# DLRM tower kernel: pair sums of the turned blocks merged into one wide accumulation per PSUM quadrant, with the side-bank hand-offs and the pacing of the first gathers reworked

A Trainium2 kernel in raw Bass, reviewed for correctness before it was run.

## The reference

~~~python
import numpy as np
import jax
import jax.numpy as jnp
def _softmax(x, axis=-1):
    return jax.nn.softmax(x, axis=axis)
def _gelu(x):
    return jax.nn.gelu(x, approximate=True)
def _silu(x):
    return jax.nn.silu(x)
def _sigmoid(x):
    return jax.nn.sigmoid(x)
def _layernorm(x, axis=-1, eps=1e-05):
    m = jnp.mean(x, axis=axis, keepdims=True)
    v = jnp.var(x, axis=axis, keepdims=True)
    return (x - m) / jnp.sqrt(v + eps)
def _scatter_add(tgt, idx, src, axis=0):
    return tgt.at[idx].add(src)
def _segment_sum(src, seg, n):
    return jax.ops.segment_sum(src, seg, n)
kernel_name = 'mk_dlrm_tower_d1_rec_r8_303dd6'
def setup_inputs(seed: int=0):
    np.random.seed(seed)
    _w = jnp.asarray
    def _rec_inputs():
        import jax
        import jax.numpy as jnp
        _tk = jax.random.key(seed)
        dense_ctx = jax.random.normal(jax.random.fold_in(_tk, 190), (1024, 16), jnp.float32)
        ids = jnp.stack([jax.random.randint(jax.random.fold_in(_tk, 200 + f), (1024,), 0, v, jnp.int32) for f, v in enumerate([12500, 125000, 1000, 12500, 12500, 125000, 12500, 125000, 1000, 1000, 1000, 1000, 1250, 1000, 1250, 12500, 1250, 1000, 12500, 1250, 12500, 12500, 1250, 1000, 1250, 1250, 1000, 1000, 1000, 1000, 1000, 1000])], axis=1)
        tbl_0 = 0.05 * jax.random.normal(jax.random.fold_in(_tk, 500 + 0), (12500, 64), jnp.float32)
        tbl_1 = 0.05 * jax.random.normal(jax.random.fold_in(_tk, 500 + 1), (125000, 64), jnp.float32)
        tbl_2 = 0.05 * jax.random.normal(jax.random.fold_in(_tk, 500 + 2), (1000, 64), jnp.float32)
        tbl_3 = 0.05 * jax.random.normal(jax.random.fold_in(_tk, 500 + 3), (12500, 64), jnp.float32)
        tbl_4 = 0.05 * jax.random.normal(jax.random.fold_in(_tk, 500 + 4), (12500, 64), jnp.float32)
        tbl_5 = 0.05 * jax.random.normal(jax.random.fold_in(_tk, 500 + 5), (125000, 64), jnp.float32)
        tbl_6 = 0.05 * jax.random.normal(jax.random.fold_in(_tk, 500 + 6), (12500, 64), jnp.float32)
        tbl_7 = 0.05 * jax.random.normal(jax.random.fold_in(_tk, 500 + 7), (125000, 64), jnp.float32)
        tbl_8 = 0.05 * jax.random.normal(jax.random.fold_in(_tk, 500 + 8), (1000, 64), jnp.float32)
        tbl_9 = 0.05 * jax.random.normal(jax.random.fold_in(_tk, 500 + 9), (1000, 64), jnp.float32)
        tbl_10 = 0.05 * jax.random.normal(jax.random.fold_in(_tk, 500 + 10), (1000, 64), jnp.float32)
        tbl_11 = 0.05 * jax.random.normal(jax.random.fold_in(_tk, 500 + 11), (1000, 64), jnp.float32)
        tbl_12 = 0.05 * jax.random.normal(jax.random.fold_in(_tk, 500 + 12), (1250, 64), jnp.float32)
        tbl_13 = 0.05 * jax.random.normal(jax.random.fold_in(_tk, 500 + 13), (1000, 64), jnp.float32)
        tbl_14 = 0.05 * jax.random.normal(jax.random.fold_in(_tk, 500 + 14), (1250, 64), jnp.float32)
        tbl_15 = 0.05 * jax.random.normal(jax.random.fold_in(_tk, 500 + 15), (12500, 64), jnp.float32)
        tbl_16 = 0.05 * jax.random.normal(jax.random.fold_in(_tk, 500 + 16), (1250, 64), jnp.float32)
        tbl_17 = 0.05 * jax.random.normal(jax.random.fold_in(_tk, 500 + 17), (1000, 64), jnp.float32)
        tbl_18 = 0.05 * jax.random.normal(jax.random.fold_in(_tk, 500 + 18), (12500, 64), jnp.float32)
        tbl_19 = 0.05 * jax.random.normal(jax.random.fold_in(_tk, 500 + 19), (1250, 64), jnp.float32)
        tbl_20 = 0.05 * jax.random.normal(jax.random.fold_in(_tk, 500 + 20), (12500, 64), jnp.float32)
        tbl_21 = 0.05 * jax.random.normal(jax.random.fold_in(_tk, 500 + 21), (12500, 64), jnp.float32)
        tbl_22 = 0.05 * jax.random.normal(jax.random.fold_in(_tk, 500 + 22), (1250, 64), jnp.float32)
        tbl_23 = 0.05 * jax.random.normal(jax.random.fold_in(_tk, 500 + 23), (1000, 64), jnp.float32)
        tbl_24 = 0.05 * jax.random.normal(jax.random.fold_in(_tk, 500 + 24), (1250, 64), jnp.float32)
        tbl_25 = 0.05 * jax.random.normal(jax.random.fold_in(_tk, 500 + 25), (1250, 64), jnp.float32)
        tbl_26 = 0.05 * jax.random.normal(jax.random.fold_in(_tk, 500 + 26), (1000, 64), jnp.float32)
        tbl_27 = 0.05 * jax.random.normal(jax.random.fold_in(_tk, 500 + 27), (1000, 64), jnp.float32)
        tbl_28 = 0.05 * jax.random.normal(jax.random.fold_in(_tk, 500 + 28), (1000, 64), jnp.float32)
        tbl_29 = 0.05 * jax.random.normal(jax.random.fold_in(_tk, 500 + 29), (1000, 64), jnp.float32)
        tbl_30 = 0.05 * jax.random.normal(jax.random.fold_in(_tk, 500 + 30), (1000, 64), jnp.float32)
        tbl_31 = 0.05 * jax.random.normal(jax.random.fold_in(_tk, 500 + 31), (1000, 64), jnp.float32)
        _rk = jax.random.fold_in(_tk, 7)
        W_top1 = 0.0441942 * jax.random.normal(jax.random.fold_in(_tk, 801), (512, 512), jnp.float32)
        W_top2 = 0.0441942 * jax.random.normal(jax.random.fold_in(_tk, 802), (512, 256), jnp.float32)
        W_top3 = 0.0625 * jax.random.normal(jax.random.fold_in(_tk, 803), (256, 1), jnp.float32)
        b_top1 = jnp.zeros((512,), jnp.float32)
        b_top2 = jnp.zeros((256,), jnp.float32)
        return (dense_ctx, ids, tbl_0, tbl_1, tbl_2, tbl_3, tbl_4, tbl_5, tbl_6, tbl_7, tbl_8, tbl_9, tbl_10, tbl_11, tbl_12, tbl_13, tbl_14, tbl_15, tbl_16, tbl_17, tbl_18, tbl_19, tbl_20, tbl_21, tbl_22, tbl_23, tbl_24, tbl_25, tbl_26, tbl_27, tbl_28, tbl_29, tbl_30, tbl_31, W_top1, b_top1, W_top2, b_top2, W_top3)
    dense_ctx, ids, tbl_0, tbl_1, tbl_2, tbl_3, tbl_4, tbl_5, tbl_6, tbl_7, tbl_8, tbl_9, tbl_10, tbl_11, tbl_12, tbl_13, tbl_14, tbl_15, tbl_16, tbl_17, tbl_18, tbl_19, tbl_20, tbl_21, tbl_22, tbl_23, tbl_24, tbl_25, tbl_26, tbl_27, tbl_28, tbl_29, tbl_30, tbl_31, W_top1, b_top1, W_top2, b_top2, W_top3 = _rec_inputs()
    def _L0_rec_setup():
        import jax, jax.numpy as jnp
        import numpy as np
        B = 256
        NUM_FIELDS = 32
        EMBED = 64
        P = NUM_FIELDS * (NUM_FIELDS - 1) // 2
        _ROW, _COL = np.triu_indices(NUM_FIELDS, k=1)
        ROW_IDX = jnp.asarray(_ROW, dtype=jnp.int32)
        COL_IDX = jnp.asarray(_COL, dtype=jnp.int32)
        key = jax.random.key(seed)
        k1, k2 = jax.random.split(key)
        emb_inputs = jax.random.normal(k1, (B, NUM_FIELDS, EMBED), dtype=jnp.float32)
        fan_in = P * EMBED
        fan_out = EMBED
        std = float(np.sqrt(2.0 / (fan_in + fan_out)))
        kernel = jax.random.normal(k2, (EMBED, P, EMBED), dtype=jnp.float32) * std
        return {'emb_inputs': emb_inputs, 'kernel': kernel}
    _L0_rec_all = _L0_rec_setup()
    _L0_rec_in = {k: v for k, v in _L0_rec_all.items() if k in ('kernel',)}
    del _L0_rec_all
    return {'dense_ctx': dense_ctx, 'ids': ids, 'tbl_0': tbl_0, 'tbl_1': tbl_1, 'tbl_2': tbl_2, 'tbl_3': tbl_3, 'tbl_4': tbl_4, 'tbl_5': tbl_5, 'tbl_6': tbl_6, 'tbl_7': tbl_7, 'tbl_8': tbl_8, 'tbl_9': tbl_9, 'tbl_10': tbl_10, 'tbl_11': tbl_11, 'tbl_12': tbl_12, 'tbl_13': tbl_13, 'tbl_14': tbl_14, 'tbl_15': tbl_15, 'tbl_16': tbl_16, 'tbl_17': tbl_17, 'tbl_18': tbl_18, 'tbl_19': tbl_19, 'tbl_20': tbl_20, 'tbl_21': tbl_21, 'tbl_22': tbl_22, 'tbl_23': tbl_23, 'tbl_24': tbl_24, 'tbl_25': tbl_25, 'tbl_26': tbl_26, 'tbl_27': tbl_27, 'tbl_28': tbl_28, 'tbl_29': tbl_29, 'tbl_30': tbl_30, 'tbl_31': tbl_31, 'W_top1': W_top1, 'b_top1': b_top1, 'W_top2': W_top2, 'b_top2': b_top2, 'W_top3': W_top3, 'L0_rec_kernel': _L0_rec_in['kernel']}
def reference(dense_ctx, ids, tbl_0, tbl_1, tbl_2, tbl_3, tbl_4, tbl_5, tbl_6, tbl_7, tbl_8, tbl_9, tbl_10, tbl_11, tbl_12, tbl_13, tbl_14, tbl_15, tbl_16, tbl_17, tbl_18, tbl_19, tbl_20, tbl_21, tbl_22, tbl_23, tbl_24, tbl_25, tbl_26, tbl_27, tbl_28, tbl_29, tbl_30, tbl_31, W_top1, b_top1, W_top2, b_top2, W_top3, L0_rec_kernel):
    import jax
    import jax.numpy as jnp
    def _L0_rec_ref(emb_inputs, kernel):
        import jax, jax.numpy as jnp
        import numpy as np
        B = 256
        NUM_FIELDS = 32
        EMBED = 64
        P = NUM_FIELDS * (NUM_FIELDS - 1) // 2
        _ROW, _COL = np.triu_indices(NUM_FIELDS, k=1)
        ROW_IDX = jnp.asarray(_ROW, dtype=jnp.int32)
        COL_IDX = jnp.asarray(_COL, dtype=jnp.int32)
        p = emb_inputs[:, ROW_IDX]
        q = emb_inputs[:, COL_IDX]
        return jnp.einsum('bne,hne,bnh->bn', p, kernel, q)
    e = jnp.stack([tbl_0[ids[:, 0]], tbl_1[ids[:, 1]], tbl_2[ids[:, 2]], tbl_3[ids[:, 3]], tbl_4[ids[:, 4]], tbl_5[ids[:, 5]], tbl_6[ids[:, 6]], tbl_7[ids[:, 7]], tbl_8[ids[:, 8]], tbl_9[ids[:, 9]], tbl_10[ids[:, 10]], tbl_11[ids[:, 11]], tbl_12[ids[:, 12]], tbl_13[ids[:, 13]], tbl_14[ids[:, 14]], tbl_15[ids[:, 15]], tbl_16[ids[:, 16]], tbl_17[ids[:, 17]], tbl_18[ids[:, 18]], tbl_19[ids[:, 19]], tbl_20[ids[:, 20]], tbl_21[ids[:, 21]], tbl_22[ids[:, 22]], tbl_23[ids[:, 23]], tbl_24[ids[:, 24]], tbl_25[ids[:, 25]], tbl_26[ids[:, 26]], tbl_27[ids[:, 27]], tbl_28[ids[:, 28]], tbl_29[ids[:, 29]], tbl_30[ids[:, 30]], tbl_31[ids[:, 31]]], axis=1)
    z = _L0_rec_ref(e, L0_rec_kernel)
    z = z.reshape(z.shape[0], -1)
    h = jnp.concatenate([z, dense_ctx], axis=1)
    h = jnp.maximum(h @ W_top1 + b_top1, 0.0)
    h = jnp.maximum(h @ W_top2 + b_top2, 0.0)
    y = h @ W_top3
    return y
_drawn_inputs = setup_inputs
def setup_inputs(seed=0):
    import zlib
    import numpy as np
    out = dict(_drawn_inputs(seed))
    spreads = {'b_top1': (0.0, 0.1), 'b_top2': (0.0, 0.1)}
    factors = {'tbl_0': 8.0,
     'tbl_1': 8.0,
     'tbl_2': 8.0,
     'tbl_3': 8.0,
     'tbl_4': 8.0,
     'tbl_5': 8.0,
     'tbl_6': 8.0,
     'tbl_7': 8.0,
     'tbl_8': 8.0,
     'tbl_9': 8.0,
     'tbl_10': 8.0,
     'tbl_11': 8.0,
     'tbl_12': 8.0,
     'tbl_13': 8.0,
     'tbl_14': 8.0,
     'tbl_15': 8.0,
     'tbl_16': 8.0,
     'tbl_17': 8.0,
     'tbl_18': 8.0,
     'tbl_19': 8.0,
     'tbl_20': 8.0,
     'tbl_21': 8.0,
     'tbl_22': 8.0,
     'tbl_23': 8.0,
     'tbl_24': 8.0,
     'tbl_25': 8.0,
     'tbl_26': 8.0,
     'tbl_27': 8.0,
     'tbl_28': 8.0,
     'tbl_29': 8.0,
     'tbl_30': 8.0,
     'tbl_31': 8.0,
     'L0_rec_kernel': 8.0}
    for name, (base, spread) in spreads.items():
        noise = np.random.default_rng([zlib.crc32(name.encode()), seed]).standard_normal(out[name].shape)
        drawn = base * np.exp(spread * noise) if base else spread * noise
        out[name] = jnp.asarray(drawn.astype(out[name].dtype))
    for name, factor in factors.items():
        out[name] = (out[name] * factor).astype(out[name].dtype)
    return out
~~~

## The kernel before

This version passed the check below.

~~~python
from contextlib import ExitStack
import numpy as np
import concourse.bass as bass
from concourse import mybir
F32 = mybir.dt.float32
I32 = mybir.dt.int32
ALU = mybir.AluOpType
ACT = mybir.ActivationFunctionType
AX_X = mybir.AxisListType.X
P = 128
FIELDS = 32
EMBED = 64
BATCH = 1024
DENSE = 16
HID1, HID2 = 512, 256
TILES = BATCH // P
PAIRS = FIELDS * (FIELDS - 1) // 2
HALVES = 2
SLOTS = 8
BANK = SLOTS * EMBED
GROUPS = 4
GROUP = FIELDS // GROUPS
GROUP_PAIRS = GROUP // 2
def full(m, c):
    return [(m, SLOTS * c, SLOTS, 0)]
def ragged(a):
    m, i = GROUP_PAIRS * a, SLOTS * a
    return [(m + 1, i, 3, 0), (m + 2, i, 5, 3)], [(m, i, 1, 0), (m + 3, i, 7, 1)]
def plan_blocks():
    order = ["SS", "TSSTSS", "TSTTSTSTSS", "TSTTSTSTSTSTTT"]
    blocks = []
    for a in range(GROUPS):
        x, y = ragged(a)
        fulls = [full(GROUP_PAIRS * a + d, c) for d in range(GROUP_PAIRS) for c in range(a)]
        group = [*fulls[:2 * a], x, *fulls[2 * a:], y]
        if a == GROUPS - 1:
            group = [*fulls[:2 * a], x, *fulls[2 * a:3 * a], y, *fulls[3 * a:]]
        blocks += zip(group, [kind == "T" for kind in order[a]], strict=True)
    assert all(len(b) == 1 and b[0][2] == SLOTS for b, turned in blocks if turned)
    return blocks
PLAN = plan_blocks()
BLOCKS = [b for b, _ in PLAN]
TURNED = [t for _, t in PLAN]
NB = len(BLOCKS)
NT = sum(TURNED)
NS = NB - NT
T_INDEX = [sum(TURNED[:n]) for n in range(NB)]
S_INDEX = [n - T_INDEX[n] for n in range(NB)]
TURNED_AT = [n for n in range(NB) if TURNED[n]]
FIRST_PARTS = [(0, 4), (4, 6), (6, 8), (8, 10), (10, 12), (12, 14), (14, 16)]
PARTS = [(0, 8), (8, 12), (12, 16)]
def part_of(parts, n):
    return next(p for p, (_, stop) in enumerate(parts) if max(m for m, _, _, _ in BLOCKS[n]) < stop)
LOW = SLOTS // 2
ON_DVE = 4
USLOTS = 3
SRING = 5
TRING = 11
EMBS = 3
AHEAD = 8
def places(n):
    out = []
    for half in range(HALVES):
        for m, i0, w, at in BLOCKS[n]:
            out += [(half * SLOTS + at + d, i0 + d, 2 * m + half) for d in range(w) if i0 + d < 2 * m + half]
    return out
def act_slots(n):
    return [s for s, _, _ in places(n) if s < HALVES * SLOTS - ON_DVE]
ACT_COLUMN = [sum(len(act_slots(k)) for k in range(n) if not TURNED[k]) for n in range(NB)]
ON_ACT = sum(len(act_slots(n)) for n in range(NB) if not TURNED[n])
STRAIGHT = ON_ACT + NS * ON_DVE
S_CHUNKS = (STRAIGHT + DENSE) // P
T_CHUNKS = NT * HALVES * SLOTS // P
CHUNKS = S_CHUNKS + T_CHUNKS
QUAD = 32
SUMS = P // 2
assert (STRAIGHT + DENSE) % P == 0 and (NT * HALVES * SLOTS) % P == 0 and CHUNKS == 4
def sum_place(g):
    return g // SUMS, QUAD * (g % (P // QUAD)), g % SUMS // (P // QUAD)
def pair_row(i, j):
    return i * (2 * FIELDS - i - 1) // 2 + j - i - 1
def w1_rows():
    rows = [None] * (T_CHUNKS * P)
    for n in range(NB):
        if TURNED[n]:
            (m, i0, _, _), = BLOCKS[n]
            for half in range(HALVES):
                for d in range(SLOTS):
                    chunk, quad, place = sum_place((T_INDEX[n] * HALVES + half) * LOW + d // 2)
                    rows[chunk * P + quad + 2 * place + d % 2] = pair_row(i0 + d, 2 * m + half)
    straight = [n for n in range(NB) if not TURNED[n]]
    rows += [pair_row(i, j) for n in straight for s, i, j in places(n) if s in act_slots(n)]
    rows += [pair_row(i, j) for n in straight for s, i, j in places(n) if s not in act_slots(n)]
    return rows + list(range(PAIRS, PAIRS + DENSE))
K_PER_LOAD = 2
K_WITH_PART = [4, 6, 8, 10, 12, 14, 16]
FIRST_TURN_AT = {0: 0, 2: 1, 4: 2, 6: 3, 10: 4, 16: 5, 21: 6}
EARLY_TURN_AT = 27
TURN_AT = {5: 1, 13: 2}
def slot_uses():
    uses = []
    for t in range(TILES):
        for n in range(NB):
            if t == 0 and n in FIRST_TURN_AT:
                uses.append(("turn", 0, FIRST_TURN_AT[n]))
            uses.append(("u", t, n))
            if t > 0 and n in TURN_AT:
                uses.append(("turn", t, TURN_AT[n]))
            if t + 1 < TILES and n == EARLY_TURN_AT:
                uses.append(("turn", t + 1, 0))
    return uses
SLOT_USE = {use: at for at, use in enumerate(slot_uses())}
def used(t, n):
    return SLOT_USE["u", t, n] + 1
def turned(t, n):
    return SLOT_USE["turn", t, part_of(PARTS if t else FIRST_PARTS, n)] + 1
assert all(turned(t, n) < used(t, n) for t in range(TILES) for n in range(NB))
CHUNK = NT // T_CHUNKS
PORTION = CHUNK // 2
LATE_SPREAD_AT, HIDDEN1_AT, LATE_HIDDEN1_AT, HIDDEN2_AT, SUMS_AT, LATE_SUMS_AT, SPREAD_AT = 5, 9, 13, 18, 23, 27, 31
LAST_SPREAD_AT = 29
STEPS = 4
def build(nc, ids, tables, k_pairs, dense, w1, b1, w2, b2, w3, ident, pick, out):
    with ExitStack() as ctx:
        def sb(name, shape, dt=F32):
            return ctx.enter_context(nc.sbuf_tensor(name, shape, dt))
        def sem(name):
            return ctx.enter_context(nc.semaphore(name))
        k_sb = sb("k_sb", [P, NB * BANK])
        emb = [sb(f"emb{u}", [P, FIELDS * EMBED]) for u in range(EMBS)]
        emb_t = [sb(f"emb_t{u}", [P, FIELDS // 2, P]) for u in range(2)]
        prod_s = [sb(f"prod_s{s}", [P, HALVES * BANK]) for s in range(SRING)]
        prod_t = [sb(f"prod_t{s}", [P, HALVES * BANK]) for s in range(TRING)]
        h0 = [sb(f"h0_{t}", [P, STRAIGHT + DENSE]) for t in range(TILES)]
        h0_t = sb("h0_t", [P, CHUNKS, P])
        h1_t = sb("h1_t", [P, 4, P])
        h2_t = sb("h2_t", [P, 2, P])
        y_row = sb("y_row", [1, BATCH])
        w1_sb = sb("w1_sb", [P, 4, HID1])
        w2_sb = sb("w2_sb", [P, 4, HID2])
        w3_sb = sb("w3_sb", [P, 2])
        b1_sb = sb("b1_sb", [P, 4])
        b2_sb = sb("b2_sb", [P, 2])
        id_sb = sb("id_sb", [P, P])
        pick_sb = sb("pick_sb", [P, 62])
        ids_sb = sb("ids_sb", [P, TILES, FIELDS], I32)
        u_ps = [ctx.enter_context(nc.psum_tensor(f"u_ps{s}", [P, HALVES * BANK], F32)) for s in range(USLOTS)]
        side_ps = ctx.enter_context(nc.psum_tensor("side_ps", [P, 4, P], F32))
        acc_ps = ctx.enter_context(nc.psum_tensor("acc_ps", [P, 2, 2 * P], F32))
        first_ids_loaded = sem("first_ids_loaded")
        ids_loaded = sem("ids_loaded")
        id_loaded = sem("id_loaded")
        pick_loaded = sem("pick_loaded")
        weights_loaded = sem("weights_loaded")
        dense_loaded = sem("dense_loaded")
        first_gathered = [sem(f"first_gathered{p}") for p in range(len(FIRST_PARTS))]
        gathered = [[sem(f"gathered{b}_{p}") for p in range(len(PARTS))] for b in range(EMBS)]
        k_loaded = [sem(f"k_loaded{c}") for c in range(NB // K_PER_LOAD)]
        slot_filled = sem("slot_filled")
        slot_emptied = sem("slot_emptied")
        summed_v = sem("summed_v")
        summed_a = sem("summed_a")
        acc_copied = sem("acc_copied")
        picked = sem("picked")
        mlp_mm = sem("mlp_mm")
        logit_mm = sem("logit_mm")
        side_copied = sem("side_copied")
        last_turned = sem("last_turned")
        last_copied = sem("last_copied")
        last_h1_mm = sem("last_h1_mm")
        last_h1_a = sem("last_h1_a")
        last_h1_v = sem("last_h1_v")
        last_h2_mm = sem("last_h2_mm")
        last_h2_a = sem("last_h2_a")
        last_h2_v = sem("last_h2_v")
        y_copied = sem("y_copied")
        stored = sem("stored")
        last = TILES - 1
        h1_ps = [u_ps[SLOT_USE["u", last, n] % USLOTS][:, half * BANK:half * BANK + P]
                 for n in (NB - 3, NB - 2) for half in range(2)]
        h2_ps = [u_ps[SLOT_USE["u", last, NB - 1] % USLOTS][:, half * BANK:half * BANK + P] for half in range(2)]
        spread_ps = acc_ps[:, (last + 1) % 2].rearrange("p (c b) -> p c b", c=S_CHUNKS)
        block = ctx.enter_context(nc.Block())
        @block.gpsimd
        def _(pool):
            pool.wait_ge(first_ids_loaded, 16)
            for t in range(TILES):
                if t == 1:
                    pool.wait_ge(ids_loaded, 16)
                for f in range(FIELDS):
                    parts = PARTS if t else FIRST_PARTS
                    part = next(p for p, (_, stop) in enumerate(parts) if f < 2 * stop)
                    arrived = gathered[t % EMBS][part] if t else first_gathered[part]
                    since = (t - 1) * NB + f - AHEAD
                    if since >= 0:
                        pool.wait_ge(slot_emptied, used(since // NB, since % NB))
                    nc.gpsimd.indirect_dma_start(
                        emb[t % EMBS][:, f * EMBED:(f + 1) * EMBED], None, tables[f],
                        bass.IndirectOffsetOnAxis(ap=ids_sb[:, t, f:f + 1], axis=0),
                    ).then_inc(arrived, 16)
        @block.sync
        def _(sp):
            by_tile = ids.rearrange("(t p) f -> p t f", p=P)
            sp.dma_start(ids_sb[:, 0], by_tile[:, 0]).then_inc(first_ids_loaded, 16)
            sp.dma_start(id_sb[:], ident).then_inc(id_loaded, 16)
            sp.dma_start(ids_sb[:, 1:], by_tile[:, 1:]).then_inc(ids_loaded, 16)
            c = 0
            for p, stop in enumerate(K_WITH_PART):
                while c < stop:
                    if c == 1 or (c > 1 and c == K_WITH_PART[p - 1]):
                        first, last = FIRST_PARTS[p]
                        sp.wait_ge(first_gathered[p], 16 * 2 * (last - first))
                    cols = slice(c * K_PER_LOAD * BANK, (c + 1) * K_PER_LOAD * BANK)
                    sp.dma_start(k_sb[:, cols], k_pairs[:, cols]).then_inc(k_loaded[c], 16)
                    c += 1
            sp.dma_start(pick_sb[:], pick).then_inc(pick_loaded, 16)
            for t in range(TILES):
                sp.dma_start(h0[t][:, STRAIGHT:], dense[bass.ts(t, P), :]).then_inc(dense_loaded, 16)
            sp.dma_start(w1_sb[:], w1.rearrange("(c p) n -> p c n", p=P)).then_inc(weights_loaded, 16)
            sp.dma_start(w2_sb[:], w2.rearrange("(c p) n -> p c n", p=P)).then_inc(weights_loaded, 16)
            sp.dma_start(w3_sb[:], w3).then_inc(weights_loaded, 16)
            sp.dma_start(b1_sb[:], b1).then_inc(weights_loaded, 16)
            sp.dma_start(b2_sb[:], b2).then_inc(weights_loaded, 16)
            for t in range(TILES):
                sp.wait_ge(y_copied, t + 1)
                sp.dma_start(out[:, bass.ts(t, P)], y_row[:, bass.ts(t, P)]).then_inc(stored, 16)
            sp.wait_ge(stored, 16 * TILES)
        @block.scalar
        def _(act):
            def sum_block(t, n):
                act.wait_ge(slot_emptied, used(t, n))
                product = prod_s[(t * NS + S_INDEX[n]) % SRING]
                for at, s in enumerate(act_slots(n)):
                    slot = product[:, s * EMBED:(s + 1) * EMBED]
                    column = ACT_COLUMN[n] + at
                    done = nc.scalar.activation(slot, slot, ACT.Copy, accum_out=acc_ps[:, t % 2, column:column + 1])
                done.then_inc(summed_a, 1)
            def copy_acc(t):
                act.wait_ge(summed_a, (t + 1) * NS)
                nc.scalar.activation(h0[t][:, :ON_ACT], acc_ps[:, t % 2, :ON_ACT], ACT.Copy).then_inc(acc_copied, 1)
            def copy_first_sums(t):
                act.wait_ge(picked, t * NT + CHUNK)
                if t > 0:
                    copy_logit(t - 1)
                nc.scalar.activation(h0_t[:, 0], side_ps[:, 0], ACT.Copy).then_inc(side_copied, 1)
            def copy_spread(t):
                act.wait_ge(mlp_mm, 3 * t + 1)
                nc.scalar.activation(h0_t[:, 1:], side_ps[:, :3], ACT.Copy).then_inc(side_copied, 1)
            def hidden1(t):
                act.wait_ge(mlp_mm, 3 * t + 2)
                for m in range(4):
                    done = nc.scalar.activation(h1_t[:, m], side_ps[:, m], ACT.Relu, bias=b1_sb[:, m:m + 1])
                done.then_inc(side_copied, 1)
            def hidden2(t):
                act.wait_ge(mlp_mm, 3 * t + 3)
                for m in range(2):
                    done = nc.scalar.activation(h2_t[:, m], side_ps[:, m], ACT.Relu, bias=b2_sb[:, m:m + 1])
                done.then_inc(side_copied, 1)
            def copy_logit(t):
                act.wait_ge(logit_mm, t + 1)
                nc.scalar.activation(y_row[:, bass.ts(t, P)], side_ps[0:1, 1], ACT.Copy).then_inc(y_copied, 1)
            for t in range(TILES):
                if t == 1:
                    act.wait_ge(weights_loaded, 80)
                for n in range(NB):
                    if not TURNED[n]:
                        sum_block(t, n)
                    if t > 0 and n == 0:
                        copy_acc(t - 1)
                    if t > 0 and n == LATE_SPREAD_AT:
                        copy_spread(t - 1)
                    if t > 0 and n == LATE_HIDDEN1_AT:
                        hidden1(t - 1)
                    if t > 0 and n == HIDDEN2_AT:
                        hidden2(t - 1)
                    if n == LATE_SUMS_AT:
                        copy_first_sums(t)
            copy_acc(last)
            act.wait_ge(last_turned, 1)
            nc.scalar.activation(h0_t[:, T_CHUNKS:], spread_ps, ACT.Copy).then_inc(last_copied, 1)
            act.wait_ge(picked, TILES * NT)
            nc.scalar.activation(h0_t[:, 1], side_ps[:, 0], ACT.Copy).then_inc(last_copied, 1)
            for m in (0, 2):
                act.wait_ge(last_h1_mm, m + 1)
                nc.scalar.activation(h1_t[:, m], h1_ps[m], ACT.Relu, bias=b1_sb[:, m:m + 1]).then_inc(last_h1_a, 1)
            act.wait_ge(last_h2_mm, 1)
            nc.scalar.activation(h2_t[:, 0], h2_ps[0], ACT.Relu, bias=b2_sb[:, 0:1]).then_inc(last_h2_a, 1)
            copy_logit(last)
        @block.vector
        def _(dve):
            def copy_turned(t, part):
                at = SLOT_USE["turn", t, part]
                dve.wait_ge(slot_filled, at + 1)
                first, last = FIRST_PARTS[part] if t == 0 else PARTS[part]
                turned_half = u_ps[at % USLOTS][:].rearrange("p (h m b) -> p m h b", h=HALVES, b=P // 2)
                nc.vector.tensor_copy(emb_t[t % 2][:, first:last, :].rearrange("p m (h b) -> p m h b", h=HALVES),
                                      turned_half[:, :last - first]).then_inc(slot_emptied, 1)
            def multiply(t, n):
                at = SLOT_USE["u", t, n]
                dve.wait_ge(slot_filled, at + 1)
                u = u_ps[at % USLOTS][:].rearrange("p (h x) -> p h x", h=HALVES)
                if TURNED[n]:
                    at = t * NT + T_INDEX[n]
                    if at >= TRING:
                        dve.wait_ge(picked, at - TRING + 1)
                    (_, i0, _, _), = BLOCKS[n]
                    low = emb_t[t % 2][:, i0 // 2:i0 // 2 + LOW, :].rearrange("p k b -> p (k b)")
                    done = nc.vector.tensor_tensor(
                        prod_t[at % TRING][:].rearrange("p (h x) -> p h x", h=HALVES), u,
                        low.unsqueeze(1).to_broadcast([P, HALVES, BANK]), ALU.mult)
                else:
                    at = t * NS + S_INDEX[n]
                    if at >= SRING:
                        dve.wait_ge(summed_a, at - SRING + 1)
                        dve.wait_ge(summed_v, at - SRING + 1)
                    product = prod_s[at % SRING][:].rearrange("p (h x) -> p h x", h=HALVES)
                    for _, i0, w, s in BLOCKS[n]:
                        cols = slice(s * EMBED, (s + w) * EMBED)
                        low = emb[t % EMBS][:, i0 * EMBED:(i0 + w) * EMBED]
                        done = nc.vector.tensor_tensor(
                            product[:, :, cols], u[:, :, cols],
                            low.unsqueeze(1).to_broadcast([P, HALVES, w * EMBED]), ALU.mult)
                done.then_inc(slot_emptied, 1)
            def sum_block(t, n):
                dve.wait_ge(slot_emptied, used(t, n))
                product = prod_s[(t * NS + S_INDEX[n]) % SRING]
                cols = slice((HALVES * SLOTS - ON_DVE) * EMBED, HALVES * SLOTS * EMBED)
                column = ON_ACT + S_INDEX[n] * ON_DVE
                nc.vector.tensor_reduce(h0[t][:, column:column + ON_DVE],
                                        product[:, cols].rearrange("p (n e) -> p n e", e=EMBED), AX_X, ALU.add,
                                        ).then_inc(summed_v, 1)
            for t in range(TILES):
                for n in range(NB):
                    if t == 0 and n in FIRST_TURN_AT:
                        copy_turned(0, FIRST_TURN_AT[n])
                    multiply(t, n)
                    if t > 0 and n in TURN_AT:
                        copy_turned(t, TURN_AT[n])
                    if t + 1 < TILES and n == EARLY_TURN_AT:
                        copy_turned(t + 1, 0)
                    if n > 0 and not TURNED[n - 1]:
                        sum_block(t, n - 1)
                if not TURNED[NB - 1]:
                    sum_block(t, NB - 1)
            dve.wait_ge(weights_loaded, 80)
            for m in (1, 3):
                dve.wait_ge(last_h1_mm, m + 1)
                nc.vector.tensor_scalar(h1_t[:, m], h1_ps[m], b1_sb[:, m:m + 1], 0.0, ALU.add, ALU.max,
                                        ).then_inc(last_h1_v, 1)
            dve.wait_ge(last_h2_mm, 2)
            nc.vector.tensor_scalar(h2_t[:, 1], h2_ps[1], b2_sb[:, 1:2], 0.0, ALU.add, ALU.max).then_inc(last_h2_v, 1)
        @block.tensor
        def _(pe):
            def slot_free(at):
                if at >= USLOTS:
                    pe.wait_ge(slot_emptied, at - USLOTS + 1)
                return u_ps[at % USLOTS]
            def turn_part(t, part):
                if t == 0:
                    first, stop = FIRST_PARTS[part]
                    pe.wait_ge(first_gathered[part], 16 * 2 * (stop - first))
                else:
                    first, stop = PARTS[part]
                    fills = t // EMBS if t % EMBS == 0 else t // EMBS + 1
                    pe.wait_ge(gathered[t % EMBS][part], 16 * 2 * (stop - first) * fills)
                u = slot_free(SLOT_USE["turn", t, part])
                for m in range(first, stop):
                    for half in range(HALVES):
                        rows = slice(half * P // 2, (half + 1) * P // 2)
                        at = half * BANK + (m - first) * P // 2
                        done = nc.tensor.transpose(u[:, at:at + P // 2],
                                                   emb[t % EMBS][rows, 2 * m * EMBED:(2 * m + 2) * EMBED],
                                                   id_sb[rows, rows])
                done.then_inc(slot_filled, 1)
            def block_u(t, n):
                pe.wait_ge(slot_emptied, turned(t, n))
                u = slot_free(SLOT_USE["u", t, n])
                if t == 0:
                    pe.wait_ge(k_loaded[n // K_PER_LOAD], 16)
                for m, _, w, s in BLOCKS[n]:
                    if TURNED[n]:
                        for d in range(LOW):
                            for half in range(HALVES):
                                rows = slice(half * EMBED, (half + 1) * EMBED)
                                done = nc.tensor.matmul(
                                    u[:, half * BANK + d * P:half * BANK + (d + 1) * P],
                                    k_sb[rows, n * BANK + d * P:n * BANK + (d + 1) * P],
                                    emb_t[t % 2][rows, m], start=True, stop=True)
                        continue
                    for half in range(HALVES):
                        rows = slice(half * EMBED, (half + 1) * EMBED)
                        done = nc.tensor.matmul(
                            u[:, half * BANK + s * EMBED:half * BANK + (s + w) * EMBED],
                            emb_t[t % 2][rows, m],
                            k_sb[rows, n * BANK + s * EMBED:n * BANK + (s + w) * EMBED], start=True, stop=True)
                done.then_inc(slot_filled, 1)
            def pick_sums(t, chunk, portion, some=range(PORTION)):
                for b in range(portion * PORTION + some.start, portion * PORTION + some.stop):
                    at = t * NT + chunk * CHUNK + b
                    pe.wait_ge(slot_emptied, used(t, TURNED_AT[chunk * CHUNK + b]))
                    for d in range(HALVES * LOW):
                        _, quad, place = sum_place(b * HALVES * LOW + d)
                        done = nc.tensor.matmul(side_ps[quad:quad + QUAD, 0],
                                                pick_sb[:, 30 - 2 * place:62 - 2 * place],
                                                prod_t[at % TRING][:, d * P:(d + 1) * P],
                                                start=(place == 0), stop=(place == QUAD // 2 - 1))
                    done.then_inc(picked, 1)
            def sums(t):
                if t > 0:
                    logit(t - 1)
                pick_sums(t, 0, 0)
            def spread(t):
                pe.wait_ge(side_copied, STEPS * t + 1)
                pick_sums(t, 1, 0)
            def late_spread(t):
                pick_sums(t, 1, 1)
                spread_straight(t, side_ps[:, 1:1 + S_CHUNKS]).then_inc(mlp_mm, 1)
            def spread_straight(t, to):
                pe.wait_ge(summed_v, (t + 1) * NS)
                pe.wait_ge(acc_copied, t + 1)
                for c in range(S_CHUNKS):
                    done = nc.tensor.transpose(to[:, c], h0[t][:, c * P:(c + 1) * P], id_sb[:])
                return done
            def hidden1(t, portion):
                if portion == 0:
                    pe.wait_ge(side_copied, STEPS * t + 2)
                for m in range(2 * portion, 2 * portion + 2):
                    for c in range(4):
                        done = nc.tensor.matmul(side_ps[:, m], w1_sb[:, c, m * P:(m + 1) * P], h0_t[:, c],
                                                start=(c == 0), stop=(c == 3))
                if portion == 1:
                    done.then_inc(mlp_mm, 1)
            def hidden2(t):
                pe.wait_ge(side_copied, STEPS * t + 3)
                for m in range(2):
                    for c in range(4):
                        done = nc.tensor.matmul(side_ps[:, m], w2_sb[:, c, m * P:(m + 1) * P], h1_t[:, c],
                                                start=(c == 0), stop=(c == 3))
                done.then_inc(mlp_mm, 1)
            def logit(t):
                pe.wait_ge(side_copied, STEPS * t + 4)
                logit_sums().then_inc(logit_mm, 1)
            def logit_sums():
                for c in range(2):
                    done = nc.tensor.matmul(side_ps[0:1, 1], w3_sb[:, c:c + 1], h2_t[:, c],
                                            start=(c == 0), stop=(c == 1))
                return done
            def last_hidden1(c, units, n):
                pe.wait_ge(slot_emptied, used(last, n))
                for m in units:
                    done = nc.tensor.matmul(h1_ps[m], w1_sb[:, c, m * P:(m + 1) * P], h0_t[:, c],
                                            start=(c == 0), stop=(c == 1))
                    if c == 1:
                        done.then_inc(last_h1_mm, 1)
            def last_hidden2():
                pe.wait_ge(slot_emptied, used(last, NB - 1))
                for c in range(4):
                    if c % 2 == 0:
                        pe.wait_ge(last_h1_a, c // 2 + 1)
                    else:
                        pe.wait_ge(last_h1_v, c // 2 + 1)
                    for m in range(2):
                        done = nc.tensor.matmul(h2_ps[m], w2_sb[:, c, m * P:(m + 1) * P], h1_t[:, c],
                                                start=(c == 0), stop=(c == 3))
                        if c == 3:
                            done.then_inc(last_h2_mm, 1)
            pe.wait_ge(id_loaded, 16)
            for t in range(TILES):
                if t == 1:
                    pe.wait_ge(weights_loaded, 80)
                    pe.wait_ge(dense_loaded, 16 * TILES)
                for n in range(NB):
                    if t == 0 and n in FIRST_TURN_AT:
                        turn_part(0, FIRST_TURN_AT[n])
                    block_u(t, n)
                    if t > 0:
                        if n == LATE_SPREAD_AT:
                            late_spread(t - 1)
                        if n == HIDDEN1_AT:
                            hidden1(t - 1, 0)
                        if n == LATE_HIDDEN1_AT:
                            hidden1(t - 1, 1)
                        if n == HIDDEN2_AT:
                            hidden2(t - 1)
                        if n in TURN_AT:
                            turn_part(t, TURN_AT[n])
                    if n == SUMS_AT:
                        if t == 0:
                            pe.wait_ge(pick_loaded, 16)
                        sums(t)
                    if n == LATE_SUMS_AT:
                        pick_sums(t, 0, 1)
                    if n == EARLY_TURN_AT and t + 1 < TILES:
                        turn_part(t + 1, 0)
                    if n == (SPREAD_AT if t + 1 < TILES else LAST_SPREAD_AT):
                        spread(t)
            last_hidden1(0, range(2), NB - 3)
            pick_sums(last, 1, 1, range(PORTION - 1))
            last_hidden1(0, range(2, 4), NB - 2)
            spread_straight(last, spread_ps).then_inc(last_turned, 1)
            pick_sums(last, 1, 1, range(PORTION - 1, PORTION))
            pe.wait_ge(last_copied, 1)
            for c in range(T_CHUNKS, CHUNKS):
                last_hidden1(c, range(4), NB - 2)
            pe.wait_ge(last_copied, 2)
            last_hidden1(1, range(4), NB - 2)
            last_hidden2()
            pe.wait_ge(last_h2_a, 1)
            pe.wait_ge(last_h2_v, 1)
            logit_sums().then_inc(logit_mm, 1)
def by_partition(v):
    return np.ascontiguousarray(np.asarray(v).reshape(-1, P).T)
def k_by_block(k):
    order = np.full((HALVES, NB, SLOTS), PAIRS)
    for n in range(NB):
        for s, i, j in places(n):
            order[s // SLOTS, n, s % SLOTS] = pair_row(i, j)
    padded = np.concatenate([k, np.zeros((EMBED, 1, EMBED), k.dtype)], axis=1)
    return np.concatenate([padded[:, order[half].reshape(-1)].reshape(EMBED, -1) for half in range(HALVES)])
def kernel(**inputs):
    import concourse.bacc as bacc
    from concourse.bass_utils import run_bass_kernel_spmd
    pick = np.zeros((P, 62), np.float32)
    pick[:EMBED, 30] = 1
    pick[EMBED:, 31] = 1
    arrays = {
        "ids": np.asarray(inputs["ids"]),
        "k_pairs": np.ascontiguousarray(k_by_block(np.asarray(inputs["L0_rec_kernel"]))),
        "dense": np.asarray(inputs["dense_ctx"]),
        "w1": np.asarray(inputs["W_top1"])[w1_rows()],
        "b1": by_partition(inputs["b_top1"]),
        "w2": np.asarray(inputs["W_top2"]),
        "b2": by_partition(inputs["b_top2"]),
        "w3": by_partition(inputs["W_top3"]),
        "ident": np.eye(P, dtype=np.float32),
        "pick": pick,
    }
    for f in range(FIELDS):
        arrays[f"tbl_{f}"] = np.asarray(inputs[f"tbl_{f}"])
    nc = bacc.Bacc("TRN2", target_bir_lowering=False, num_devices=1)
    ap = {n: nc.dram_tensor(n, a.shape, mybir.dt.from_np(a.dtype), kind="ExternalInput").ap()
          for n, a in arrays.items()}
    out = nc.dram_tensor("out", (1, BATCH), F32, kind="ExternalOutput").ap()
    build(nc, ap["ids"], [ap[f"tbl_{f}"] for f in range(FIELDS)], ap["k_pairs"], ap["dense"],
          ap["w1"], ap["b1"], ap["w2"], ap["b2"], ap["w3"], ap["ident"], ap["pick"], out)
    r = run_bass_kernel_spmd(nc, [arrays], core_ids=[0])
    return r.results[0]["out"].reshape(BATCH, 1)
~~~

## The change

The change halves the number of picking matmuls. Each one now streams 256 product columns, so both turned chunks of the hidden input collect side by side in `side_ps[:, :2]`, one accumulation group per quadrant running over all sixteen turned blocks. Both chunks and the straight part then leave PSUM in a single ScalarE copy, which drops the separate first-chunk copy and lowers `STEPS` to 3; the logit moves to the last column block of the bank. The last tile's first hidden layer starts with the straight chunks, and the gathers of tiles 0 and 1 are paced by slot progress so that early loads are not crowded.

~~~diff
--- before.py
+++ after.py
@@ -57,8 +57,10 @@
 SRING = 5
 TRING = 11
 EMBS = 3
 AHEAD = 8
+FIRST_GATHERS = {16: ("turn", 0, 1), 20: ("turn", 0, 2), 24: ("u", 0, 5), 28: ("turn", 0, 3)}
+SECOND_FROM = 8
 def places(n):
     out = []
     for half in range(HALVES):
         for m, i0, w, at in BLOCKS[n]:
@@ -72,12 +74,12 @@
 S_CHUNKS = (STRAIGHT + DENSE) // P
 T_CHUNKS = NT * HALVES * SLOTS // P
 CHUNKS = S_CHUNKS + T_CHUNKS
 QUAD = 32
-SUMS = P // 2
+PICK = T_CHUNKS * P
 assert (STRAIGHT + DENSE) % P == 0 and (NT * HALVES * SLOTS) % P == 0 and CHUNKS == 4
-def sum_place(g):
-    return g // SUMS, QUAD * (g % (P // QUAD)), g % SUMS // (P // QUAD)
+def sum_place(b, half, d):
+    return d % T_CHUNKS, QUAD * (half * HALVES + d // T_CHUNKS), b
 def pair_row(i, j):
     return i * (2 * FIELDS - i - 1) // 2 + j - i - 1
 def w1_rows():
     rows = [None] * (T_CHUNKS * P)
@@ -85,9 +87,9 @@
         if TURNED[n]:
             (m, i0, _, _), = BLOCKS[n]
             for half in range(HALVES):
                 for d in range(SLOTS):
-                    chunk, quad, place = sum_place((T_INDEX[n] * HALVES + half) * LOW + d // 2)
+                    chunk, quad, place = sum_place(T_INDEX[n], half, d // 2)
                     rows[chunk * P + quad + 2 * place + d % 2] = pair_row(i0 + d, 2 * m + half)
     straight = [n for n in range(NB) if not TURNED[n]]
     rows += [pair_row(i, j) for n in straight for s, i, j in places(n) if s in act_slots(n)]
     rows += [pair_row(i, j) for n in straight for s, i, j in places(n) if s not in act_slots(n)]
@@ -114,13 +116,13 @@
     return SLOT_USE["u", t, n] + 1
 def turned(t, n):
     return SLOT_USE["turn", t, part_of(PARTS if t else FIRST_PARTS, n)] + 1
 assert all(turned(t, n) < used(t, n) for t in range(TILES) for n in range(NB))
-CHUNK = NT // T_CHUNKS
-PORTION = CHUNK // 2
+PORTION = NT // 4
 LATE_SPREAD_AT, HIDDEN1_AT, LATE_HIDDEN1_AT, HIDDEN2_AT, SUMS_AT, LATE_SUMS_AT, SPREAD_AT = 5, 9, 13, 18, 23, 27, 31
 LAST_SPREAD_AT = 29
-STEPS = 4
+STEPS = 3
+LOGIT = CHUNKS - 1
 def build(nc, ids, tables, k_pairs, dense, w1, b1, w2, b2, w3, ident, pick, out):
     with ExitStack() as ctx:
         def sb(name, shape, dt=F32):
             return ctx.enter_context(nc.sbuf_tensor(name, shape, dt))
@@ -190,11 +192,13 @@
                 for f in range(FIELDS):
                     parts = PARTS if t else FIRST_PARTS
                     part = next(p for p, (_, stop) in enumerate(parts) if f < 2 * stop)
                     arrived = gathered[t % EMBS][part] if t else first_gathered[part]
-                    since = (t - 1) * NB + f - AHEAD
-                    if since >= 0:
+                    since = SECOND_FROM + f // 2 if t == 1 else (t - 1) * NB + f - AHEAD
+                    if t > 0:
                         pool.wait_ge(slot_emptied, used(since // NB, since % NB))
+                    elif f in FIRST_GATHERS:
+                        pool.wait_ge(slot_emptied, SLOT_USE[FIRST_GATHERS[f]] + 1)
                     nc.gpsimd.indirect_dma_start(
                         emb[t % EMBS][:, f * EMBED:(f + 1) * EMBED], None, tables[f],
                         bass.IndirectOffsetOnAxis(ap=ids_sb[:, t, f:f + 1], axis=0),
                     ).then_inc(arrived, 16)
@@ -237,16 +241,11 @@
                 done.then_inc(summed_a, 1)
             def copy_acc(t):
                 act.wait_ge(summed_a, (t + 1) * NS)
                 nc.scalar.activation(h0[t][:, :ON_ACT], acc_ps[:, t % 2, :ON_ACT], ACT.Copy).then_inc(acc_copied, 1)
-            def copy_first_sums(t):
-                act.wait_ge(picked, t * NT + CHUNK)
-                if t > 0:
-                    copy_logit(t - 1)
-                nc.scalar.activation(h0_t[:, 0], side_ps[:, 0], ACT.Copy).then_inc(side_copied, 1)
             def copy_spread(t):
                 act.wait_ge(mlp_mm, 3 * t + 1)
-                nc.scalar.activation(h0_t[:, 1:], side_ps[:, :3], ACT.Copy).then_inc(side_copied, 1)
+                nc.scalar.activation(h0_t[:], side_ps[:], ACT.Copy).then_inc(side_copied, 1)
             def hidden1(t):
                 act.wait_ge(mlp_mm, 3 * t + 2)
                 for m in range(4):
                     done = nc.scalar.activation(h1_t[:, m], side_ps[:, m], ACT.Relu, bias=b1_sb[:, m:m + 1])
@@ -257,9 +256,11 @@
                     done = nc.scalar.activation(h2_t[:, m], side_ps[:, m], ACT.Relu, bias=b2_sb[:, m:m + 1])
                 done.then_inc(side_copied, 1)
             def copy_logit(t):
                 act.wait_ge(logit_mm, t + 1)
-                nc.scalar.activation(y_row[:, bass.ts(t, P)], side_ps[0:1, 1], ACT.Copy).then_inc(y_copied, 1)
+                if t + 1 < TILES:
+                    act.wait_ge(picked, (t + 1) * NT + PORTION)
+                nc.scalar.activation(y_row[:, bass.ts(t, P)], side_ps[0:1, LOGIT], ACT.Copy).then_inc(y_copied, 1)
             for t in range(TILES):
                 if t == 1:
                     act.wait_ge(weights_loaded, 80)
                 for n in range(NB):
@@ -272,15 +273,15 @@
                     if t > 0 and n == LATE_HIDDEN1_AT:
                         hidden1(t - 1)
                     if t > 0 and n == HIDDEN2_AT:
                         hidden2(t - 1)
-                    if n == LATE_SUMS_AT:
-                        copy_first_sums(t)
+                    if t > 0 and n == SUMS_AT:
+                        copy_logit(t - 1)
             copy_acc(last)
             act.wait_ge(last_turned, 1)
             nc.scalar.activation(h0_t[:, T_CHUNKS:], spread_ps, ACT.Copy).then_inc(last_copied, 1)
             act.wait_ge(picked, TILES * NT)
-            nc.scalar.activation(h0_t[:, 1], side_ps[:, 0], ACT.Copy).then_inc(last_copied, 1)
+            nc.scalar.activation(h0_t[:, :T_CHUNKS], side_ps[:, :T_CHUNKS], ACT.Copy).then_inc(last_copied, 1)
             for m in (0, 2):
                 act.wait_ge(last_h1_mm, m + 1)
                 nc.scalar.activation(h1_t[:, m], h1_ps[m], ACT.Relu, bias=b1_sb[:, m:m + 1]).then_inc(last_h1_a, 1)
             act.wait_ge(last_h2_mm, 1)
@@ -393,65 +394,68 @@
                             u[:, half * BANK + s * EMBED:half * BANK + (s + w) * EMBED],
                             emb_t[t % 2][rows, m],
                             k_sb[rows, n * BANK + s * EMBED:n * BANK + (s + w) * EMBED], start=True, stop=True)
                 done.then_inc(slot_filled, 1)
-            def pick_sums(t, chunk, portion, some=range(PORTION)):
-                for b in range(portion * PORTION + some.start, portion * PORTION + some.stop):
-                    at = t * NT + chunk * CHUNK + b
-                    pe.wait_ge(slot_emptied, used(t, TURNED_AT[chunk * CHUNK + b]))
-                    for d in range(HALVES * LOW):
-                        _, quad, place = sum_place(b * HALVES * LOW + d)
-                        done = nc.tensor.matmul(side_ps[quad:quad + QUAD, 0],
-                                                pick_sb[:, 30 - 2 * place:62 - 2 * place],
-                                                prod_t[at % TRING][:, d * P:(d + 1) * P],
-                                                start=(place == 0), stop=(place == QUAD // 2 - 1))
+            def pick_sums(t, first, stop):
+                for b in range(first, stop):
+                    at = t * NT + b
+                    pe.wait_ge(slot_emptied, used(t, TURNED_AT[b]))
+                    for half in range(HALVES):
+                        for d in range(0, LOW, T_CHUNKS):
+                            _, quad, place = sum_place(b, half, d)
+                            cols = slice(half * BANK + d * P, half * BANK + d * P + PICK)
+                            done = nc.tensor.matmul(
+                                side_ps[quad:quad + QUAD, :T_CHUNKS].rearrange("p c b -> p (c b)"),
+                                pick_sb[:, 30 - 2 * place:62 - 2 * place], prod_t[at % TRING][:, cols],
+                                start=(b == 0), stop=(b == NT - 1))
                     done.then_inc(picked, 1)
             def sums(t):
                 if t > 0:
                     logit(t - 1)
-                pick_sums(t, 0, 0)
-            def spread(t):
-                pe.wait_ge(side_copied, STEPS * t + 1)
-                pick_sums(t, 1, 0)
+                pick_sums(t, 0, PORTION)
+            def late_sums(t):
+                if t > 0:
+                    pe.wait_ge(y_copied, t)
+                pick_sums(t, PORTION, 2 * PORTION)
             def late_spread(t):
-                pick_sums(t, 1, 1)
-                spread_straight(t, side_ps[:, 1:1 + S_CHUNKS]).then_inc(mlp_mm, 1)
+                pick_sums(t, 3 * PORTION, NT)
+                spread_straight(t, side_ps[:, T_CHUNKS:]).then_inc(mlp_mm, 1)
             def spread_straight(t, to):
                 pe.wait_ge(summed_v, (t + 1) * NS)
                 pe.wait_ge(acc_copied, t + 1)
                 for c in range(S_CHUNKS):
                     done = nc.tensor.transpose(to[:, c], h0[t][:, c * P:(c + 1) * P], id_sb[:])
                 return done
             def hidden1(t, portion):
                 if portion == 0:
-                    pe.wait_ge(side_copied, STEPS * t + 2)
+                    pe.wait_ge(side_copied, STEPS * t + 1)
                 for m in range(2 * portion, 2 * portion + 2):
                     for c in range(4):
                         done = nc.tensor.matmul(side_ps[:, m], w1_sb[:, c, m * P:(m + 1) * P], h0_t[:, c],
                                                 start=(c == 0), stop=(c == 3))
                 if portion == 1:
                     done.then_inc(mlp_mm, 1)
             def hidden2(t):
-                pe.wait_ge(side_copied, STEPS * t + 3)
+                pe.wait_ge(side_copied, STEPS * t + 2)
                 for m in range(2):
                     for c in range(4):
                         done = nc.tensor.matmul(side_ps[:, m], w2_sb[:, c, m * P:(m + 1) * P], h1_t[:, c],
                                                 start=(c == 0), stop=(c == 3))
                 done.then_inc(mlp_mm, 1)
             def logit(t):
-                pe.wait_ge(side_copied, STEPS * t + 4)
+                pe.wait_ge(side_copied, STEPS * t + 3)
                 logit_sums().then_inc(logit_mm, 1)
             def logit_sums():
                 for c in range(2):
-                    done = nc.tensor.matmul(side_ps[0:1, 1], w3_sb[:, c:c + 1], h2_t[:, c],
+                    done = nc.tensor.matmul(side_ps[0:1, LOGIT], w3_sb[:, c:c + 1], h2_t[:, c],
                                             start=(c == 0), stop=(c == 1))
                 return done
-            def last_hidden1(c, units, n):
-                pe.wait_ge(slot_emptied, used(last, n))
-                for m in units:
+            def last_hidden1(c):
+                pe.wait_ge(slot_emptied, used(last, NB - 2))
+                for m in range(4):
                     done = nc.tensor.matmul(h1_ps[m], w1_sb[:, c, m * P:(m + 1) * P], h0_t[:, c],
-                                            start=(c == 0), stop=(c == 1))
-                    if c == 1:
+                                            start=(c == T_CHUNKS), stop=(c == T_CHUNKS - 1))
+                    if c == T_CHUNKS - 1:
                         done.then_inc(last_h1_mm, 1)
             def last_hidden2():
                 pe.wait_ge(slot_emptied, used(last, NB - 1))
                 for c in range(4):
@@ -488,23 +492,22 @@
                         if t == 0:
                             pe.wait_ge(pick_loaded, 16)
                         sums(t)
                     if n == LATE_SUMS_AT:
-                        pick_sums(t, 0, 1)
+                        late_sums(t)
                     if n == EARLY_TURN_AT and t + 1 < TILES:
                         turn_part(t + 1, 0)
                     if n == (SPREAD_AT if t + 1 < TILES else LAST_SPREAD_AT):
-                        spread(t)
-            last_hidden1(0, range(2), NB - 3)
-            pick_sums(last, 1, 1, range(PORTION - 1))
-            last_hidden1(0, range(2, 4), NB - 2)
+                        pick_sums(t, 2 * PORTION, 3 * PORTION)
+            pick_sums(last, 3 * PORTION, NT - 1)
             spread_straight(last, spread_ps).then_inc(last_turned, 1)
-            pick_sums(last, 1, 1, range(PORTION - 1, PORTION))
+            pick_sums(last, NT - 1, NT)
             pe.wait_ge(last_copied, 1)
             for c in range(T_CHUNKS, CHUNKS):
-                last_hidden1(c, range(4), NB - 2)
+                last_hidden1(c)
             pe.wait_ge(last_copied, 2)
-            last_hidden1(1, range(4), NB - 2)
+            for c in range(T_CHUNKS):
+                last_hidden1(c)
             last_hidden2()
             pe.wait_ge(last_h2_a, 1)
             pe.wait_ge(last_h2_v, 1)
             logit_sums().then_inc(logit_mm, 1)
~~~

## The check

The check is the build for the chip, then a run in the instruction-level simulator with its race detector on. The run must end, and the outputs must be finite and agree with the reference within bounds. The ways it can end:

A. it passes
B. a data race: two accesses to the same memory (SBUF, PSUM or DRAM) that nothing orders, a PSUM bank conflict among them
C. a semaphore race: a wait that different increments can meet, or an increment or clear that is not ordered with a wait and can change what the wait sees
D. deadlock or hang: instructions wait on each other for ever, whether the build finds the cycle, the simulator stops, or the run times out
E. NaN or inf turns up in an output or on the way
F. wrong values: finite, but they differ from the reference by more than the check allows
G. a read of memory that was never written or still holds another tile's data, or an access out of bounds
H. the build refuses the kernel: no space, an operand or instruction that the hardware rules do not allow, or a check of the builder such as low-precision accumulation
I. the chip stops the program with an error

## The review, before the run

**Layout.** There are 32 blocks, with NT = NS = 16. `sum_place(b, half, d)` gives chunk d%2, quadrant 32·(2·half + d//2) and place b.
- A matmul at d = 0 or 2 reads 256 columns. Its first 128 land in chunk 0 and the next 128 in chunk 1.
- `w1_rows` calls the same function with `d // 2` and adds `2 * place + d % 2`. That matches the pick matrix, where partitions below 64 feed row 2·place. It names 16·2·8 = 256 distinct rows.
- The pick slice runs from 0 to 62 at its extremes, inside `[P, 62]`. The output is 1 KiB within one bank.

**Accumulation group.** `side_ps` is exactly one bank. The Trainium skill's PSUM page says a starting matmul clears the written bits over the whole bank in the quadrants it touches, so nothing may start there between b = 0 and b = 15.
- Picks run at n = 23, 27 and 31 (29 in the last tile), then at n = 5 of the next tile.
- hidden1 and hidden2 of the previous tile run at n = 9, 13 and 18. `logit(t - 1)` precedes b = 0. The straight transposes follow b = 15.
- In the last tile the transposes between picks 14 and 15 go to `acc_ps`, another bank.
- Each quadrant gets one matmul per b, so `start=(b == 0)` fires once per quadrant.

**Logit read inside the open group.** This place deserves the least trust. The logit sits in column block 3 and the picks in blocks 0 and 1. The picks' start clears the logit's bits but not its data, and the earlier version also read the logit after such a start.
- ScalarE waits for `picked >= (t + 1) * NT + PORTION`, so PE has finished its first portion.
- PE's next write to the bank, `late_sums`, waits for `y_copied >= t`. No bank overlap remains.
- The last tile skips the `picked` wait, and nothing writes the bank after its logit.

**Semaphore counts.**
- `side_copied` rises by 3 per tile (spread, hidden1, hidden2). The waits are 3t+1, 3t+2 and 3t+3.
- `mlp_mm` still rises by 3.
- `logit_mm` and `y_copied` reach 8.
- `picked` reaches 128, which the final copy awaits.

**Deadlock through the product ring.**
- With TRING = 11, turned index 15 needs `picked >= 16t + 5`, supplied at n = 27. That pick needs the logit copy at ScalarE's n = 23, which needs only PE's n = 23 work.
- Index 14 needs 16t + 4, already supplied at n = 23.
- While ScalarE waits, VectorE can pass straight blocks 24, 26 and 28, since the straight ring holds five.

**Gather pacing.**
- Field 16 waits for use 3 (turn part 1, fields 8–11). Field 20 waits for use 6 (fields 12–15). Field 24 waits for `u(0,5)`, use 8. Field 28 waits for turn part 3, use 9 (fields 16–19).
- Each awaited use depends only on gathers issued earlier and on K loads gated by earlier parts.
- Tile 1 waits for tile-0 blocks 8 to 23. Its first 16 fields need block 15 at most, before the turn at n = 27.
- Later tiles keep the old formula, which is positive for t ≥ 2.

**Final tile.**
- `h1_ps` holds four slices in four banks, so interleaved groups are safe. The order is 2, 3, 0, 1 with `start=(c == T_CHUNKS)` and the stop at c = 1.
- The wait on block NB-2 covers both slots, since VectorE empties them in order.
- ScalarE writes `h0_t[:, :2]` while PE reads chunks 2 and 3, which are disjoint. `last_copied >= 2` guards chunks 0 and 1.

**Other reuse.** `h0_t` is rewritten only after ScalarE has seen `mlp_mm` for the previous hidden1. `h2_t` is rewritten after `logit_mm`. Every element of `side_ps` is written before the whole-bank copy. The removed names `CHUNK` and `SUMS` have no remaining use.

**Numerics.** Everything stays fp32; only which row holds which sum changes, and the order in which the last tile's first hidden layer adds its chunks.

Chances: A 86%, B 3%, C 1%, D 3%, E 1%, F 2%, G 2%, H 2%, I 0%.

Forecast: A

## The result

The version passed the check. It also gave the right result on a Trainium2 chip.

## Which parts matter

Each of these was run through the same check:

- the change without its part at lines 426 to 441 (from `pe.wait_ge(side_copied, STEPS * t + 2)`) of the kernel before: deadlocked ("DeadlockException: Deadlock detected! / simulate(): machine quiescent with 50 timeline(s) still parked — deadlock: /   core 0 I-1093: parked on SemWait { wait: SyncWait { sync_type: semaphore, id: 155, ant_name: Some("y_copied"), wait_mode: sem_ge_imm, wait_value: Some(1), wait_reg: None }, receive_overhead_ns: 0 }")

## Why

**Renumbered `side_copied` waits.** These are the only lines that a run decides. With `copy_first_sums` gone, ScalarE raises `side_copied` three times for each tile but the last: in `copy_spread`, `hidden1` and `hidden2`. `STEPS = 3` and the PE waits `STEPS * t + 1`, `+ 2` and `+ 3` match that.

In the run without the part, sixteen lines counted from the quoted start take in the old `+ 2`, `+ 3` and `+ 4` waits, now read with `STEPS = 3`. In trip t = 1, PE reaches `hidden1(t - 1, 0)` at n = 9 and waits for `side_copied >= 2`. ScalarE's `copy_spread(0)` at n = 5 gives only 1.

ScalarE's next increment is in its `hidden1(0)` at n = 13, behind `act.wait_ge(mlp_mm, 3 * t + 2)`. The second `mlp_mm` increment comes from PE's portion 1 at n = 13, after its stuck n = 9. That is a cycle.

The tool prints a wait on `y_copied` for 1. Two lines can ask for that value: SyncE's first `sp.wait_ge(y_copied, t + 1)`, and PE's `pe.wait_ge(y_copied, t)` at n = 27 of t = 1. PE cannot have passed n = 9, so by this reading the parked line is SyncE's and is a consequence. The tool names no engine.

**Logit read inside an open pick group.** `side_ps` is one 2 KiB bank. At n = 23 PE writes the logit of t - 1, then picks 0 to 3. ScalarE waits for `logit_mm` and for `picked, (t + 1) * NT + PORTION`, so PE's writes are finished. PE's next write to the bank, `late_sums` at n = 27, waits for `y_copied`. Without the `picked` wait, or without the `y_copied` wait, PE could write the bank while ScalarE reads quadrant 0 of it (not run).

The logit also had to leave column block 1. The old picks wrote only block 0; the new ones write `:T_CHUNKS`, blocks 0 and 1, before ScalarE reads. A logit left in block 1 would be overwritten (not run). `LOGIT = CHUNKS - 1` puts it in block 3, which PE next writes with the straight transposes (in the last tile, with that tile's own logit), after `y_copied`.

**The long accumulation.** Each quadrant gets one matmul per b, with `start=(b == 0)` and `stop=(b == NT - 1)`. The Trainium skill's page "PSUM — Partial Sum Buffer" says that a starting matmul clears the written bits of the whole bank in its quadrants. No other start in this bank may therefore fall between b = 0 and b = 15.

Picks run at n = 23, 27, 31 (29 in the last tile) and 5 of the next trip (after the loop in the last tile). The earlier tile's hidden layers run at n = 9, 13 and 18, before b = 0. `logit` precedes b = 0 and the side-bank transposes follow b = 15. The last tile's transposes, between picks 14 and 15, go to `acc_ps`. A hidden layer moved inside the span would lose partial sums (not run).

**Row order.** The matmul and `w1_rows` both take quadrant and place from `sum_place(b, half, d)`. The 256-column slice at d puts column block d in chunk 0 and d + 1 in chunk 1, which is `d % T_CHUNKS`. Changing one side only could give finite wrong values (not run).

**Product ring and gathers.** Turned index 15 needs `picked >= 16t + 5`, supplied at n = 27. Index 14 needs `16t + 4`, supplied at n = 23. Fields 16, 20, 24 and 28 wait for uses 3, 6, 8 and 9, which need, among the gathers, only fields issued earlier. Tile 1's first sixteen fields wait for block 15 at most, and its first turn comes at n = 27.

**Not settled.** No run isolates the logit move, the `y_copied` wait, the accumulation flags, the last tile's order or the gather pacing. Those rest on reading and on the pass as a whole.

## On a chip

This version gave the right result on a Trainium2 chip, which is shown above. The check's race detector looks for PSUM bank conflicts that nothing orders; the chip run adds a right result under real timing. The skill page on PSUM says that such a collision raises an error and can corrupt data, and for the logit read the waits on `logit_mm`, `picked` and `y_copied` in the code are what exclude it.

## The review in hindsight

The forecast was right. The step that carries most weight in the light of the runs is "`side_copied` rises by 3 per tile (spread, hidden1, hidden2). The waits are 3t+1, 3t+2 and 3t+3." The run without the renumbered waits deadlocked, as that count predicts.

The review also picked the logit read inside the open group as the least trusted place. It closed it with both directions of the hand-off, `picked` for ScalarE and `y_copied` for PE.

One gap is real but harmless: it states that the logit sits in block 3 without saying that the old place, block 1, had become part of the wider pick output. It therefore did not say that `LOGIT` is needed for correctness. No run tests that point.

## What to carry to other kernels

When a change removes one increment of a counting semaphore per trip, recount every wait on it, both the factor per trip and the offset. Here the new factor with the old offsets deadlocked. The wait the tool prints may be a downstream one, so place each engine in code order before naming the cycle. When an accumulation group is made longer or wider in a PSUM bank, list every start in that bank between its first and last matmul, because the PSUM page says each start clears the written bits of the whole bank in its quadrants.
